# A change to a kernel

A Trainium2 kernel in raw Bass. Each change is traced through the code before it is run; then its result is given, and at the end why.

## The inputs

From the reference program:

~~~python
kernel_name = 'mk_gnn_preln_d2_gnn_r8_5d20ee'
~~~

The reference program's inputs, by name, type and shape:

~~~text
x: float32 [6250, 48]
src: int32 [200000]
dst: int32 [200000]
edge_attr_40: float32 [200000, 40]
edge_weight: float32 [200000]
node_type_119: int32 [6250]
node_vec: float32 [6250]
L0_gnn_Wq: float32 [4, 48, 48]
L0_gnn_gq: float32 [4, 48]
L0_gnn_bq: float32 [4, 48]
L0_gnn_Wk: float32 [4, 48, 48]
L0_gnn_gk: float32 [4, 48]
L0_gnn_bk: float32 [4, 48]
L0_gnn_Wm: float32 [4, 48, 48]
L0_gnn_Wu: float32 [4, 96, 48]
L0_gnn_go: float32 [4, 48]
L0_gnn_bo: float32 [4, 48]
L0_gnn_F1W: float32 [40, 48]
L0_gnn_F1b: float32 [48]
L0_gnn_F2W: float32 [48, 48]
L0_gnn_F2b: float32 [48]
L0_gnn_gn: float32 [48]
L0_gnn_bn: float32 [48]
L0_gnn_emb: float32 [119, 32]
L0_gnn_adapt: float32 [32, 32]
~~~

## The kernel

This version passes the check below. Parts that the changes do not touch are left out, as marked.

~~~python
from contextlib import ExitStack
import concourse.bass as bass
from concourse import mybir
F32, BF16, FP8, I32 = mybir.dt.float32, mybir.dt.bfloat16, mybir.dt.float8e4, mybir.dt.int32
ALU, ACT, AX = mybir.AluOpType, mybir.ActivationFunctionType, mybir.AxisListType
ds = bass.ds
N, E, H, RBF, L, G, NELEM = 6250, 200000, 48, 40, 4, 32, 119
CUT, KSTEP, ALPHA = 6.0, 5, 0.8
P = 128
NB = -(-N // P)
TAIL = N - (NB - 1) * P
NPAD = NB * P
CAP = P
EP = 125
ET = E // EP
NS = 8
SC = ET // NS
JB = 10
CELLS = NB * NB
GRID = CELLS * P
NOV = E // P
F_SRC, F_DST, F_W, F_BS, F_BD, RW = 40, 41, 42, 43, 44, 45
GC = 7
NG = NB // GC
KW = H + 1
DW = 2 * H + 1
GW = H + 1 + G
BIG = 1e30
HALF_PI = 1.5707963267948966
ENGINES = ("sync", "tensor", "vector", "scalar", "gpsimd")
def build(nc, x, src, dst, edge_attr_40, edge_weight, node_type_119, node_vec, Wq, gq, bq, Wk, gk, bk, Wm, Wu, go,
          bo, F1W, F1b, F2W, F2b, gn, bn, emb, adapt, out, debug=None):
    REC = nc.dram_tensor("edge_records", (GRID + NOV * P, RW), F32)
    OHD = nc.dram_tensor("one_hots", (NB, NG, P, 3 * GC * P // 4), F32)
    ADJ = nc.dram_tensor("adjacency", (NB, P, NB * P), BF16)
    rec_rows = REC[0:GRID, :].rearrange("(b p c) w -> b p (c w)", p=P, c=NB)
    rec_extra = REC[GRID:GRID + NOV * P, :].rearrange("(j p) w -> j p w", p=P)
    adj_groups = ADJ[:, :, :].rearrange("b s e -> s b e")
    ctx = ExitStack()
    with ctx:
        def sem(name):
            return ctx.enter_context(nc.semaphore(name))
        order, turn, absorb = sem("order"), sem("turn"), sem("absorb")
        s_load, s_edges, s_pe, s_dve, s_rank, s_idx = (sem(n) for n in
            ("prep_load", "edge_loads", "prep_pe", "prep_dve", "rank_done", "slots_done"))
        s_asm = sem("records_assembled")
        s_scat = [sem(f"records_scattered_{k}") for k in range(10)]
        s_hpe, s_hdve = sem("hist_pe"), sem("hist_dve")
        s_aload = [sem(f"adj_loaded_{k}") for k in range(2)]
        s_apes, s_afold = sem("adj_multiplied"), sem("adj_folded")
        def scope():
            return ExitStack()
        def sb(stack, name, shape, dt=F32):
            return stack.enter_context(nc.sbuf_tensor(name, shape, dt))
        X = sb(ctx, "X", [P, NB, H])
        HN = sb(ctx, "HN", [P, NB, H])
        ACC = sb(ctx, "ACC", [P, NB, KW])
        SMAX = sb(ctx, "SMAX", [P, NB])
        DEG = sb(ctx, "DEG", [P, NB])
        MULT = sb(ctx, "MULT", [P, NB])
        LOGM = sb(ctx, "LOGM", [P, NB])
        STAT = sb(ctx, "STAT", [P, 4, NB])
        iota_f = sb(ctx, "iota_f", [P, P])
        iota_i = sb(ctx, "iota_i", [P, P], I32)
        part_f = sb(ctx, "part_f", [P, 1])
        part_i = sb(ctx, "part_i", [P, 1], I32)
        ident = sb(ctx, "ident", [P, P])
        ident8 = sb(ctx, "ident8", [P, P], FP8)
        ones8 = sb(ctx, "ones8", [P, 1], FP8)
        ones_row = sb(ctx, "ones_row", [1, P])
        half_pi = sb(ctx, "half_pi", [P, 1])
        zero1 = sb(ctx, "zero1", [P, 1])
        LP = sb(ctx, "LP", [P, 6, L, H])
        GN = sb(ctx, "GN", [P, 2, H])
        WQK = sb(ctx, "WQK", [H, L, 2 * H])
        WM = sb(ctx, "WM", [H, L, H])
        WU = sb(ctx, "WU", [H, L, 2, H])
        F1 = sb(ctx, "F1", [RBF, H])
        F1B = sb(ctx, "F1B", [H, 1])
        F2 = sb(ctx, "F2", [H, H])
        F2B = sb(ctx, "F2B", [1, H])
        n_extra = sb(ctx, "n_extra", [1, 1], I32)
        psum = ctx.enter_context(nc.psum_tensor("psum", [P, 8 * 512], F32))
        def bank(b, n=1):
            return psum[:, b * 512:(b + n) * 512]
        with scope() as st:
            src_i, dst_i = sb(st, "src_i", [EP, ET], I32), sb(st, "dst_i", [EP, ET], I32)
            tmp_i = sb(st, "tmp_i", [EP, ET], I32)
# ... lines 89 to 108 left out
            rec_out = sb(st, "rec_out", [EP, 2, NS, 5, RW])
            zeros = sb(st, "zeros", [P, NB * RW])
        ze_tab = sb(ctx, "ze_tab", [P, NB, 2 * G])
        with scope() as st:
            z_row = sb(st, "z_row", [NELEM, NPAD], I32)
            z_hot = sb(st, "z_hot", [NELEM, NPAD])
            EMB = sb(st, "EMB", [NELEM, 2 * G])
            embT = sb(st, "embT", [G, NELEM])
            adapt_sb = sb(st, "adapt_sb", [G, G])
        with scope() as st:
            TD = sb(st, "TD", [P, 3, NB, DW], BF16)
            TS = sb(st, "TS", [P, 3, NB, KW], BF16)
            with scope() as s2:
                HT = sb(s2, "HT", [H, NPAD])
                AT = sb(s2, "AT", [H, NPAD])
                W1 = sb(s2, "W1", [P, NB, DW])
                W2 = sb(s2, "W2", [P, NB, DW])
            with scope() as s2:
                rec = sb(s2, "rec", [P, GC, RW])
                td_row = sb(s2, "td_row", [P, 3, DW], BF16)
                ts_row = sb(s2, "ts_row", [P, 3, KW], BF16)
                oh = sb(s2, "oh", [P, NG, 3, GC, P], FP8)
                oh_d = sb(s2, "oh_d", [P, GC, P], FP8)
                os32 = sb(s2, "os32", [P, GC, P])
                adj_out = sb(s2, "adj_out", [P, GC, P], BF16)
                attrT = sb(s2, "attrT", [RBF, GC * P])
                act1 = sb(s2, "act1", [H, GC * P])
                src_e = sb(s2, "src_e", [P, GC, G])
                gate = sb(s2, "gate", [P, GC, H])
                cw = sb(s2, "cw", [P, 3, GC])
                val = sb(s2, "val", [P, GC, KW])
                xk = sb(s2, "xk", [P, GC, KW])
                runmax = sb(s2, "runmax", [P, P])
                rowmax = sb(s2, "rowmax", [P, 4])
                smax3 = sb(s2, "smax3", [P, 3], BF16)
                S = sb(s2, "S", [P, NB])
                ES = sb(s2, "ES", [P, 2, NB])
                HE = sb(s2, "HE", [P, NB, H])
                VAL = sb(s2, "VAL", [P, NB, KW])
        with scope() as st:
            AJ = sb(st, "AJ", [P, 2, NB, 4 * P], BF16)
            dinv = sb(st, "dinv", [P, NB])
            g_f = sb(st, "g_f", [P, NB, H])
            g_r = sb(st, "g_r", [P, NB, H])
            g3 = sb(st, "g3", [P, NB, 3, H], BF16)
            mm = sb(st, "mm", [P, NB, H])
            rec_l = sb(st, "rec_l", [P, RW])
            ohs_l, ohd_l, ohsT_l = (sb(st, n, [P, P]) for n in ("ohs_l", "ohd_l", "ohsT_l"))
            val_l = sb(st, "val_l", [P, H])
        block = ctx.enter_context(nc.Block())
        def program(name, e):
            count = [0]
            def serial(steps, wait_last=False):
                for who, fn, inc in steps:
                    if who == name:
                        e.wait_ge(order, count[0])
                        fn(e).then_inc(order, inc)
                    count[0] += inc
            def barrier():
                for who in ENGINES:
                    if who == name:
                        e.wait_ge(order, count[0])
                        e.drain().then_inc(order, 1)
                    count[0] += 1
                e.wait_ge(order, count[0])
            turns = e.alloc_register("turns_" + name)
            e.reg_mov(turns, 1)
            if name == "sync":
                e.sem_inc(turn, 1)
            def in_turn(steps):
                off = 0
                for who, fn, inc in steps:
                    if who == name:
                        e.wait_ge(turn, e.snap(turns, min_val=1, max_val=1 << 29) + off)
                        e.sem_inc(absorb, 1)
                        fn(e).then_inc(turn, inc)
                    off += inc
                e.reg_add(turns, turns, off)
            def in_turn_end():
                e.wait_ge(turn, e.snap(turns, min_val=1, max_val=1 << 29))
                e.sem_inc(absorb, 1)
            def sy(fn): return ("sync", fn, 16)
            def po(fn): return ("gpsimd", fn, 1)
            def v(fn): return ("vector", fn, 1)
            def a(fn): return ("scalar", fn, 1)
            def t(fn): return ("tensor", fn, 1)
            def many(fns):
                def run(e):
                    for f in fns:
                        last = f(e)
                    return last
                return run
            def bc(ap, shape):
                return ap.broadcast_to(shape)
            def load_all():
                flat = lambda w: w.rearrange("l h -> (l h)").partition_broadcast(P)
# ... lines 205 to 214 left out
                def mult_main(e):
                    with nc.allow_non_contiguous_dma(reason="one column of node values per block"):
                        return e.dma_start(MULT[:, 0:NB - 1], node_vec[0:(NB - 1) * P].rearrange("(b p) -> p b", p=P))
# ... lines 218 to 243 left out
            def count_cells():
# ... lines 245 to 266 left out
                HG = NS
                groups = ET // HG
                iota49 = lambda n: iota_f[0:EP, 0:NB].unsqueeze(1).broadcast_to([EP, n, NB])
                if name == "vector":
                    e.tensor_scalar(iota_f[:, :], iota_f[:, :], 1.0, None, ALU.subtract).then_inc(s_hdve, 1)
                    e.wait_ge(s_hdve, 1)
                    for g in range(groups):
# ... lines 274 to 276 left out
                        e.tensor_tensor(one_bs[:, g % 2], iota49(HG), bs_f[:, c0:c0 + HG].unsqueeze(2).broadcast_to([EP, HG, NB]), ALU.is_equal)
                        e.tensor_tensor(one_bd[:, g % 2], iota49(HG), bd_f[:, c0:c0 + HG].unsqueeze(2).broadcast_to([EP, HG, NB]), ALU.is_equal).then_inc(s_hdve, 1)
                    e.wait_ge(s_hpe, groups)
                if name == "tensor":
                    for g in range(groups):
                        e.wait_ge(s_hdve, g + 2)
                        for k in range(HG):
                            c = g * HG + k
                            s, i = c // SC, c % SC
                            last = e.matmul(bank(0)[0:NB, s * NB:(s + 1) * NB], one_bs[:, g % 2, k, :], one_bd[:, g % 2, k, :],
                                            start=i == 0, stop=i == SC - 1)
                        last.then_inc(s_hpe, 1)
                tot, over, chunks, before = cell[:, 0], cell[:, 1], cell[:, 2], cell[:, 3]
                steps = [
# ... lines 291 to 312 left out
            def extra_count():
                e.wait_ge(order, count[0])
                e.sem_inc(absorb, 1)
                return e.value_load(n_extra[0:1, 0:1], min_val=0, max_val=NOV)
            def fill_extra():
                barrier()
                n = extra_count()
                with e.If(n > 0):
                    with e.Fori(0, n) as j:
                        in_turn([sy(lambda e: e.dma_start(rec_extra[ds(j, 1), :, :].rearrange("o p w -> (o p) w"), zeros[:, 0:RW]))])
                    in_turn_end()
                barrier()
            def place_edges():
                ITER = SC
# ... lines 327 to 331 left out
                def scattered(i):
                    e.wait_ge(s_scat[i % 10], 16 * NS * (i // 10 + 1))
                at4 = lambda ps, s, w, tot=4: (s // 4) * 512 + (s % 4) * w
                if name == "sync":
                    for b in range(ITER // JB):
                        if b:
                            e.wait_ge(s_asm, 2 * b)
                        e.dma_start(attr_in[:, :, :, :].rearrange("p s i r -> p s (i r)"),
                                    attr[:, :, b * JB * RBF:(b + 1) * JB * RBF]).then_inc(s_edges, 16)
                if name == "scalar":
                    for b in range(ITER // JB):
                        e.wait_ge(s_edges, 16 * (b + 1))
                        for h in range(2):
# ... lines 345 to 348 left out
                            for k in range(5):
                                j = 5 * h + k
                                e.copy(rec_out[:, n % 2, :, k, 0:RBF], attr_in[:, :, j, :])
                                last = e.copy(rec_out[:, n % 2, :, k, RBF:RW], fields_s[:, :, b * JB + j, :])
                            last.then_inc(s_asm, 1)
                if name == "tensor":
                    for i in range(ITER):
                        if i:
                            e.wait_ge(s_rank, i)
                        for s in range(NS):
# ... lines 359 to 361 left out
                            last = e.transpose(bsT[0:NB, o:o + EP], bs_f[:, col:col + 1].broadcast_to([EP, NB]), ident_e)
                        last.then_inc(s_pe, 1)
                        e.wait_ge(s_dve, 2 * i + 1)
                        for s in range(NS):
                            e.matmul(hist_ps[0:NB, s * NB:(s + 1) * NB], one_bs[:, i % 2, s, :], one_bd[:, i % 2, s, :], start=True, stop=True)
                        for s in range(NS):
                            o = at4(None, s, 2 * NB)
                            last = e.matmul(found_ps[0:EP, o:o + 2 * NB], one_bsT[:, s, :], base[:, s, :, :].rearrange("p a b -> p (a b)"), start=True, stop=True)
                        last.then_inc(s_pe, 1)
                if name == "vector":
                    iota49 = iota_f[0:EP, 0:NB].unsqueeze(1).broadcast_to([EP, NS, NB])
                    for i in range(ITER):
# ... lines 374 to 379 left out
                        for h in range(2):
                            last = e.tensor_scalar(one_bsT[:, 4 * h:4 * h + 4, :].rearrange("p s e -> p (s e)"), bsT[0:NB, h * 512:h * 512 + 4 * EP],
                                                   part_f[0:NB, 0:1], None, ALU.is_equal)
                        last.then_inc(s_dve, 1)
                        for s in range(NS):
                            o = at4(None, s, EP)
                            last = e.scalar_tensor_tensor(junk[:, s, :], keyT[0:EP, o:o + EP], key_f[:, s * SC + i:s * SC + i + 1], lower[:, :],
                                                          ALU.is_equal, ALU.mult, accum_out=rank[:, s:s + 1])
                        last.then_inc(s_rank, 1)
                        e.wait_ge(s_pe, 2 * i + 2)
                        for h in range(2):
# ... lines 391 to 394 left out
                        c = [0]
                        def link(ins):
                            c[0] += 1
                            ins.then_inc(s_load, 1)
                            e.wait_ge(s_load, 6 * i + c[0])
                        link(e.tensor_reduce(found[:, :, :], look[:, :, :, :], AX.X, ALU.add))
# ... lines 401 to 408 left out
                if name == "gpsimd":
                    for i in range(ITER):
                        e.wait_ge(s_idx, i + 1)
                        e.wait_ge(s_asm, i // 5 + 1)
                        for s in range(NS):
                            e.indirect_dma_start(REC[:, :], bass.IndirectOffsetOnAxis(ap=slot_i[:, i % 4, s:s + 1], axis=0),
                                                 rec_out[:, (i // 5) % 2, s, i % 5, :], None).then_inc(s_scat[i % 10], 16)
                    for i in range(ITER - 10, ITER):
                        scattered(i)
                barrier()
                serial([v(lambda e: e.tensor_scalar(iota_f[:, :], iota_f[:, :], 1.0, None, ALU.add))])
            def wide(ap, w=H):
                return ap.unsqueeze(2).broadcast_to([P, NB, w])
            def every(ap, w=H):
                return ap.unsqueeze(1).broadcast_to([P, NB, w])
            def normalise(to, of, tmp, g=None, b=None):
                mean, var = STAT[:, 0, :], STAT[:, 1, :]
                steps = [
# ... lines 427 to 440 left out
            def split(parts, of, rest):
                return [
                    a(lambda e: e.copy(parts[0], of)),
                    v(lambda e: e.tensor_tensor(rest, of, parts[0], ALU.subtract)),
                    a(lambda e: e.copy(parts[1], rest)),
                    v(lambda e: e.tensor_tensor(parts[2], rest, parts[1], ALU.subtract)),
                ]
            def transposed(to, of):
                steps = []
                for b0 in range(0, NB, 16):
                    n = min(16, NB - b0)
                    steps += [
                        t(many([lambda e, b0=b0, k=k: e.transpose(bank(0, 4)[0:H, k * P:(k + 1) * P], of[:, b0 + k, 0:H], ident[:, :])
                                for k in range(n)])),
                        a(lambda e, b0=b0, n=n: e.copy(to[:, b0 * P:(b0 + n) * P], bank(0, 4)[0:H, 0:n * P])),
                    ]
                return steps
# ... lines 458 to 498 left out
            def after_gate():
                tot = STAT[:, 2, :]
                serial([
                    v(lambda e: e.tensor_scalar(tot, ACC[:, :, H], 1e-8, None, ALU.max)),
                    v(lambda e: e.reciprocal(STAT[:, 3, :], tot)),
                    v(lambda e: e.tensor_tensor(W1[:, :, 0:H], ACC[:, :, 0:H], wide(STAT[:, 3, :]), ALU.mult)),
                    v(lambda e: e.tensor_tensor(W1[:, :, 0:H], W1[:, :, 0:H], HN[:, :, :], ALU.add)),
                    *normalise(HN[:, :, :], W1[:, :, 0:H], W2[:, :, 0:H], GN[:, 0, :], GN[:, 1, :]),
                ])
# ... lines 508 to 550 left out
            def one(ap):
                return ap
            def bd_of(bd, k, n=1):
                return slice(bd + k, bd + k + n) if isinstance(bd, int) else ds(bd, n)
            def build_one_hots(n, ohg):
                spots = bank(0, 2)
                where = lambda f: rec[:, 0:n, f:f + 1].broadcast_to([P, n, P])
                iotas = iota_f[:, :].unsqueeze(1).broadcast_to([P, n, P])
                flip = lambda of: t(many([lambda e, c=c: e.matmul(spots[:, c * P:(c + 1) * P], of[:, c, :], ident8[:, :], start=True, stop=True) for c in range(n)]))
                take = lambda k: a(lambda e: e.activation(ohg[:, k, 0:n, :], spots[:, 0:n * P].rearrange("p (c e) -> p c e", c=n), ACT.Copy, saturate=False))
                return [
                    v(lambda e: e.tensor_tensor(ohg[:, 2, 0:n, :], iotas, where(F_SRC), ALU.is_equal, saturate=False)),
                    v(lambda e: e.tensor_tensor(oh_d[:, 0:n, :], iotas, where(F_DST), ALU.is_equal, saturate=False)),
                    flip(ohg[:, 2, :, :]), take(0), flip(oh_d[:, :, :]), take(1),
                ]
            def gather(n, spot, hot, rows, width):
                return t(many([lambda e, c=c, k=k: e.matmul(spot(c), hot[:, c, :], rows(c, k)[:, 0:width], start=k == 0, stop=k == 2)
                               for c in range(n) for k in range(3)]))
            def stage_src(bs, w=KW):
                return v(lambda e: e.tensor_copy(ts_row[:, :, 0:w], TS[:, :, ds(bs, 1), 0:w].rearrange("p k o w -> p k (o w)")))
            def stage_dst(bd, w=DW):
                return v(lambda e: e.tensor_copy(td_row[:, :, 0:w], TD[:, :, ds(bd, 1), 0:w].rearrange("p k o w -> p k (o w)")))
            def dst_rows(bd):
                return (lambda c, k: TD[:, k, bd + c, :]) if isinstance(bd, int) else (lambda c, k: td_row[:, k, :])
            src_rows = lambda c, k: ts_row[:, k, :]
            def scatter(n, hots, vals, spot):
                return t(many([lambda e, c=c: e.matmul(spot, hots[:, c, :], vals[:, c, :], start=c == 0, stop=c == n - 1) for c in range(n)]))
            d_spot = lambda c: bank(2, 2)[:, c * P:c * P + DW]
            d_all = lambda n: bank(2, 2)[:, 0:GC * P].rearrange("p (c w) -> p c w", w=P)[:, 0:n, :]
            q_spot = lambda c: bank(4)[:, c * KW:(c + 1) * KW]
            q_all = lambda n, w=KW: bank(4)[:, 0:n * KW].rearrange("p (c w) -> p c w", w=KW)[:, :, 0:w]
            def gate_values(n, ohg, bs, bd):
                both = range(0, n * P, 512)
                return [
# ... lines 585 to 610 left out
                ]
            def degrees(n, bd):
                return [
                    t(many([lambda e, c=c: e.matmul(bank(7)[:, c:c + 1], oh_d[:, c, :], ones8[:, :], start=True, stop=True) for c in range(n)])),
                    v(lambda e: e.tensor_tensor(DEG[:, bd_of(bd, 0, n)], DEG[:, bd_of(bd, 0, n)], bank(7)[:, 0:n], ALU.add)),
                ]
            def adjacency(ohg, bs, g):
                return [
                    t(many([lambda e, c=c: e.matmul(bank(0, 2)[:, c * P:(c + 1) * P], ohg[:, 2, c, :], oh_d[:, c, :], start=True, stop=True) for c in range(GC)])),
                    a(lambda e: e.copy(adj_out[:, :, :], bank(0, 2)[:, 0:GC * P].rearrange("p (c e) -> p c e", c=GC))),
                    sy(lambda e: e.dma_start(ADJ[ds(bs, 1), :, g * GC * P:(g + 1) * GC * P].rearrange("o p w -> (o p) w"),
                                             adj_out[:, :, :].rearrange("p c e -> p (c e)"))),
                    sy(lambda e: e.dma_start(OHD[ds(bs, 1), g, :, :].rearrange("o p w -> (o p) w"), ohg.rearrange("p k c e -> p (k c e)").bitcast(F32))),
                ]
            def load_rec(bs, g):
                return sy(lambda e: e.dma_start(rec[:, :, :].rearrange("p c w -> p (c w)"),
                                                rec_rows[ds(bs, 1), :, g * GC * RW:(g + 1) * GC * RW].rearrange("o p w -> (o p) w")))
            def extra_chunks(body):
                barrier()
                n = extra_count()
                with e.If(n > 0):
                    with e.Fori(0, n) as j:
                        in_turn([sy(lambda e: e.dma_start(rec[:, 0, :], rec_extra[ds(j, 1), :, :].rearrange("o p w -> (o p) w")))])
                        in_turn_end()
                        bs = e.value_load(rec[0:1, 0, F_BS:F_BS + 1].bitcast(I32), min_val=0, max_val=NB - 1)
                        bd = e.value_load(rec[0:1, 0, F_BD:F_BD + 1].bitcast(I32), min_val=0, max_val=NB - 1)
                        in_turn([(who, lambda e: e.drain(), 1) for who in ENGINES])
                        in_turn(body(bs, bd))
                    in_turn_end()
                barrier()
            def gate_pass():
                barrier()
                with e.Fori(0, NB) as bs:
                    in_turn([stage_src(bs, G)])
                    for g in range(NG):
                        ohg = oh[:, g]
                        in_turn([load_rec(bs, g), *build_one_hots(GC, ohg), *adjacency(ohg, bs, g), *degrees(GC, g * GC), *gate_values(GC, ohg, bs, g * GC)])
                in_turn_end()
                extra_chunks(lambda bs, bd: [stage_src(bs, G), stage_dst(bd, GW), *build_one_hots(1, oh[:, 0]), *degrees(1, bd), *gate_values(1, oh[:, 0], bs, bd)])
            def scores(n, ohg, bs, bd, to):
                return [
                    gather(n, d_spot, ohg[:, 1], dst_rows(bd), DW),
                    gather(n, q_spot, ohg[:, 0], src_rows, KW),
                    v(lambda e: e.scalar_tensor_tensor(xk[:, 0:n, 0:RBF], rec[:, 0:n, 0:RBF], 0.1, d_all(n)[:, :, 0:RBF], ALU.mult, ALU.add)),
                    v(lambda e: e.tensor_copy(xk[:, 0:n, RBF:KW], d_all(n)[:, :, RBF:KW])),
                    v(lambda e: e.tensor_tensor(xk[:, 0:n, :], xk[:, 0:n, :], q_all(n), ALU.mult)),
                    v(lambda e: e.tensor_reduce(to, xk[:, 0:n, :], AX.X, ALU.add)),
                ]
            def running_max(n, hots, score):
                return [a(lambda e: e.activation(os32[:, 0:n, :], hots[:, 0:n, :], ACT.Copy, bias=-BIG, scale=BIG))] + [
                    v(lambda e, c=c: e.scalar_tensor_tensor(runmax[:, :], os32[:, c, :], score(c), runmax[:, :], ALU.add, ALU.max)) for c in range(n)]
            def row_max(bs):
                return [
                    t(lambda e: e.transpose(bank(6)[:, 0:P], runmax[:, :], ident[:, :])),
                    v(lambda e: e.tensor_reduce(rowmax[:, 0:1], bank(6)[:, 0:P], AX.X, ALU.max)),
                    v(lambda e: e.tensor_tensor(SMAX[:, ds(bs, 1)], SMAX[:, ds(bs, 1)], rowmax[:, 0:1], ALU.max)),
                ]
            def weights(n, hot, bs, score, es):
                r = rowmax
                return [
                    v(lambda e: e.tensor_copy(r[:, 0:1], SMAX[:, ds(bs, 1)])),
                    v(lambda e: e.tensor_copy(smax3[:, 0:1], r[:, 0:1])),
                    v(lambda e: e.tensor_tensor(r[:, 1:2], r[:, 0:1], smax3[:, 0:1], ALU.subtract)),
                    v(lambda e: e.tensor_copy(smax3[:, 1:2], r[:, 1:2])),
                    v(lambda e: e.tensor_tensor(smax3[:, 2:3], r[:, 1:2], smax3[:, 1:2], ALU.subtract)),
                    t(many([lambda e, c=c: e.matmul(bank(6)[:, 3 * c:3 * c + 3], hot(c), smax3[:, :], start=True, stop=True) for c in range(n)])),
                    v(lambda e: e.tensor_reduce(es[:, 0, 0:n], bank(6)[:, 0:3 * n].rearrange("p (c k) -> p c k", k=3), AX.X, ALU.add)),
                    v(lambda e: e.tensor_tensor(es[:, 0, 0:n], score, es[:, 0, 0:n], ALU.subtract)),
                    v(lambda e: e.tensor_scalar(es[:, 0, 0:n], es[:, 0, 0:n], 20.0, None, ALU.min)),
                    a(lambda e: e.activation(es[:, 1, 0:n], es[:, 0, 0:n], ACT.Exp)),
                ]
            def extra_max(bs, bd):
                return [stage_src(bs), stage_dst(bd), *build_one_hots(1, oh[:, 0]), *scores(1, oh[:, 0], bs, bd, S[:, 0:1]),
                        v(lambda e: e.memset(runmax[:, :], -BIG)),
                        *running_max(1, oh[:, 0, 2], lambda c: S[:, 0:1]), *row_max(bs)]
            def extra_sum(bs, bd):
                return [stage_src(bs), stage_dst(bd), *build_one_hots(1, oh[:, 0]), *scores(1, oh[:, 0], bs, bd, S[:, 0:1]),
                        *weights(1, lambda c: oh[:, 0, 0, 0, :], bs, S[:, 0:1], ES[:, :, :]),
                        v(lambda e: e.tensor_scalar(VAL[:, 0, 0:H], d_spot(0)[:, KW:DW], ES[:, 1, 0:1], None, ALU.mult)),
                        v(lambda e: e.tensor_copy(VAL[:, 0, H:KW], ES[:, 1, 0:1])),
                        a(lambda e: e.copy(os32[:, 0, :], oh[:, 0, 2, 0, :])),
                        scatter(1, os32, VAL, bank(7)[:, 0:KW]),
                        v(lambda e: e.tensor_tensor(ACC[:, ds(bs, 1), :], ACC[:, ds(bs, 1), :], bank(7)[:, 0:KW].unsqueeze(1), ALU.add))]
            def attention_pass():
                extra_chunks(extra_max)
                with e.Fori(0, NB) as bs:
                    in_turn([v(lambda e: e.memset(runmax[:, :], -BIG)), stage_src(bs)])
                    for g in range(NG):
                        ohg = oh[:, g]
                        c0 = g * GC
                        in_turn([
                            load_rec(bs, g),
                            sy(lambda e, ohg=ohg, g=g: e.dma_start(ohg.rearrange("p k c e -> p (k c e)").bitcast(F32), OHD[ds(bs, 1), g, :, :].rearrange("o p w -> (o p) w"))),
                            *scores(GC, ohg, bs, c0, S[:, c0:c0 + GC]),
                            a(lambda e, c0=c0: e.copy(HE[:, c0:c0 + GC, :], d_all(GC)[:, :, KW:DW])),
                            *running_max(GC, ohg[:, 2], lambda c, c0=c0: S[:, c0 + c:c0 + c + 1]),
                        ])
                    in_turn([
                        *row_max(bs),
                        *weights(NB, lambda c: oh[:, c // GC, 0, c % GC, :], bs, S[:, :], ES[:, :, :]),
                        v(lambda e: e.tensor_tensor(VAL[:, :, 0:H], HE[:, :, :], ES[:, 1, :].unsqueeze(2).broadcast_to([P, NB, H]), ALU.mult)),
                        v(lambda e: e.tensor_copy(VAL[:, :, H:KW], ES[:, 1, :].unsqueeze(2))),
                    ])
                    for g in range(NG):
                        in_turn([
                            a(lambda e, g=g: e.copy(os32[:, :, :], oh[:, g, 2, :, :])),
                            t(many([lambda e, g=g, c=c: e.matmul(bank(7)[:, 0:KW], os32[:, c, :], VAL[:, g * GC + c, :],
                                                                 start=g + c == 0, stop=g * GC + c == NB - 1) for c in range(GC)])),
                        ])
                    in_turn([v(lambda e: e.tensor_tensor(ACC[:, ds(bs, 1), :], ACC[:, ds(bs, 1), :], bank(7)[:, 0:KW].unsqueeze(1), ALU.add))])
                in_turn_end()
                extra_chunks(extra_sum)
            def spread_setup():
                serial([
                    v(lambda e: e.tensor_tensor(X[:, :, :], X[:, :, :], HN[:, :, :], ALU.add)),
                    *normalise(HN[:, :, :], X[:, :, :], mm[:, :, :]),
                    v(lambda e: e.tensor_scalar(HN[:, :, :], HN[:, :, :], 0.0, None, ALU.max)),
                    a(lambda e: e.activation(STAT[:, 0, :], DEG[:, :], ACT.Sqrt)),
                    v(lambda e: e.reciprocal(dinv[:, :], STAT[:, 0, :])),
                    v(lambda e: e.tensor_tensor(g_f[:, :, :], HN[:, :, :], wide(dinv[:, :]), ALU.mult)),
                ])
            tiles = [(b, min(4, NB - b)) for b in range(0, NB, 4)]
            def spread_extra(bs, bd):
                hot = lambda to, f: v(lambda e: e.tensor_tensor(to[:, :], iota_f[:, :], rec_l[:, f:f + 1].broadcast_to([P, P]), ALU.is_equal))
                return [
                    hot(ohs_l, F_SRC), hot(ohd_l, F_DST),
                    t(lambda e: e.transpose(bank(4)[:, 0:P], ohs_l[:, :], ident[:, :])),
                    a(lambda e: e.copy(ohsT_l[:, :], bank(4)[:, 0:P])),
                    v(lambda e: e.tensor_copy(val_l[:, :], g_f[:, ds(bs, 1), :].rearrange("p o h -> p (o h)"))),
                    t(lambda e: e.matmul(bank(5)[:, 0:H], ohsT_l[:, :], val_l[:, :], start=True, stop=True)),
                    a(lambda e: e.copy(val_l[:, :], bank(5)[:, 0:H])),
                    t(lambda e: e.matmul(bank(6)[:, 0:H], ohd_l[:, :], val_l[:, :], start=True, stop=True)),
                    v(lambda e: e.tensor_tensor(mm[:, ds(bd, 1), :], mm[:, ds(bd, 1), :], bank(6)[:, 0:H].unsqueeze(1), ALU.add)),
                ]
            def spread_extra_chunks():
                barrier()
                n = extra_count()
                with e.If(n > 0):
                    with e.Fori(0, n) as j:
                        in_turn([sy(lambda e: e.dma_start(rec_l[:, :], rec_extra[ds(j, 1), :, :].rearrange("o p w -> (o p) w")))])
                        in_turn_end()
                        bs = e.value_load(rec_l[0:1, F_BS:F_BS + 1].bitcast(I32), min_val=0, max_val=NB - 1)
                        bd = e.value_load(rec_l[0:1, F_BD:F_BD + 1].bitcast(I32), min_val=0, max_val=NB - 1)
                        in_turn([(who, lambda e: e.drain(), 1) for who in ENGINES])
                        in_turn(spread_extra(bs, bd))
                    in_turn_end()
                barrier()
            def spread_step(k):
                serial(split([g3[:, :, j, :] for j in range(3)], g_f[:, :, :], g_r[:, :, :]))
                barrier()
                for i, (b0, nb) in enumerate(tiles):
# ... lines 762 to 766 left out
                    if name == "tensor":
# ... lines 768 to 770 left out
                        for c in range(nb):
                            spot = bank(2 * (n % 2), 2)[:, c * 256:c * 256 + 3 * H]
                            for bs in range(NB):
                                last = e.matmul(spot, AJ[:, n % 2, bs, c * P:(c + 1) * P], g3[:, bs, :, :].rearrange("p k h -> p (k h)"),
                                                start=bs == 0, stop=bs == NB - 1)
                        last.then_inc(s_apes, 1)
                    if name == "vector":
                        e.wait_ge(s_apes, n + 1)
                        spots = bank(2 * (n % 2), 2).rearrange("p (c w) -> p c w", w=256)[:, 0:nb, 0:3 * H]
                        e.tensor_reduce(mm[:, b0:b0 + nb, :], spots.rearrange("p c (k h) -> p c h k", k=3), AX.X, ALU.add).then_inc(s_afold, 1)
                spread_extra_chunks()
                serial([
# ... lines 783 to 788 left out
            def store():
                serial([
                    v(lambda e: e.tensor_tensor(X[:, :, :], X[:, :, :], mm[:, :, :], ALU.add)),
                    sy(lambda e: e.dma_start(out[0:(NB - 1) * P, :].rearrange("(b p) h -> p b h", p=P), X[:, 0:NB - 1, :])),
                    sy(lambda e: e.dma_start(out[(NB - 1) * P:N, :], X[0:TAIL, NB - 1, :])),
                ])
# ... lines 795 to 831 left out
def kernel(x, src, dst, edge_attr_40, edge_weight, node_type_119, node_vec, L0_gnn_Wq, L0_gnn_gq, L0_gnn_bq, L0_gnn_Wk,
# ... lines 833 to 846 left out
    args = {name: nc.dram_tensor(f"in_{name}", a.shape, mybir.dt.from_np(a.dtype), kind="ExternalInput").ap()
            for name, a in arrays.items()}
    out = nc.dram_tensor("out", (N, H), F32, kind="ExternalOutput").ap()
# ... lines 850 to 853 left out
~~~

## The check

Each version is built for the chip and then run in the instruction-level simulator with its race detector on. The run must end, and the outputs must be finite and agree with the reference within bounds. A version can fail by a data race, a semaphore race, a deadlock, NaN or inf, wrong values, a read of memory that it has not written, or a refusal by the build. The simulator fills memory that was never written with NaN and refuses most reads of bytes that still belong to an earlier tile.

## Change 1, to the kernel above

~~~diff
--- before.py
+++ after.py
@@ -48,6 +48,31 @@
         s_hpe, s_hdve = sem("hist_pe"), sem("hist_dve")
         s_aload = [sem(f"adj_loaded_{k}") for k in range(2)]
         s_apes, s_afold = sem("adj_multiplied"), sem("adj_folded")
+        class Rows:
+            def __init__(self, name, each, owner):
+                self.sem, self.each, self.owner = sem(name), each, owner
+        gathered = Rows("cells_gathered", NG, "tensor")
+        flipped = Rows("maxima_flipped", 1, "tensor")
+        max_gathered = Rows("maxima_gathered", 1, "tensor")
+        summed = Rows("cells_summed", NG, "tensor")
+        dve_link = Rows("dve_link", 2 * NG, "vector")
+        multiplied = Rows("scores_multiplied", NG, "vector")
+        maxed = Rows("cells_maxed", NG, "vector")
+        combined = Rows("maxima_combined", 1, "vector")
+        row_maxed = Rows("row_maximum", 2, "vector")
+        folded = Rows("maxima_folded", 1, "vector")
+        added = Rows("row_added", 1, "vector")
+        carried = Rows("features_carried", NG, "scalar")
+        masked = Rows("masks_ready", NG, "scalar")
+        raised = Rows("weights_raised", 1, "scalar")
+        widened = Rows("one_hots_widened", NG, "scalar")
+        staged = Rows("source_rows_staged", 1, "gpsimd")
+        parted = Rows("maxima_parted", 4, "gpsimd")
+        bounded = Rows("scores_bounded", 2, "gpsimd")
+        weighted = Rows("values_weighted", NG, "gpsimd")
+        all_rows = [gathered, flipped, max_gathered, summed, dve_link, multiplied, maxed, combined, row_maxed, folded,
+                    added, carried, masked, raised, widened, staged, parted, bounded, weighted]
+        s_cells = [[sem(f"cells_loaded_{p}_{g}") for g in range(NG)] for p in range(2)]
         def scope():
             return ExitStack()
         def sb(stack, name, shape, dt=F32):
@@ -141,10 +166,23 @@
                 runmax = sb(s2, "runmax", [P, P])
                 rowmax = sb(s2, "rowmax", [P, 4])
                 smax3 = sb(s2, "smax3", [P, 3], BF16)
-                S = sb(s2, "S", [P, NB])
-                ES = sb(s2, "ES", [P, 2, NB])
-                HE = sb(s2, "HE", [P, NB, H])
-                VAL = sb(s2, "VAL", [P, NB, KW])
+                S1 = sb(s2, "S1", [P, 1])
+                ES = sb(s2, "ES", [P, 2, 1])
+                V1 = sb(s2, "V1", [P, 1, KW])
+            with scope() as s2:
+                cells = sb(s2, "cells", [P, 2, NG, 3, GC, P], FP8)
+                recs = sb(s2, "recs", [P, 2, NG, GC, RW])
+                values = sb(s2, "values", [P, 2, NB, KW])
+                mask = sb(s2, "mask", [P, 2, GC, P])
+                wide_hot = sb(s2, "wide_hot", [P, 2, GC, P])
+                xks = sb(s2, "xks", [P, 2, GC, KW])
+                score = sb(s2, "score", [P, 2, NB])
+                slot_max = sb(s2, "slot_max", [P, GC, P])
+                slot_top = sb(s2, "slot_top", [P, P])
+                top = sb(s2, "top", [P, 4])
+                top3 = sb(s2, "top3", [P, 3], BF16)
+                edge_top = sb(s2, "edge_top", [P, 3, NB])
+                ts2 = sb(s2, "ts2", [P, 2, 3, KW], BF16)
         with scope() as st:
             AJ = sb(st, "AJ", [P, 2, NB, 4 * P], BF16)
             dinv = sb(st, "dinv", [P, NB])
@@ -175,6 +213,18 @@
             e.reg_mov(turns, 1)
             if name == "sync":
                 e.sem_inc(turn, 1)
+            row = e.alloc_register("row_" + name)
+            e.reg_mov(row, 2)
+            loads = [e.alloc_register(f"loads_{k}_{name}") for k in range(2)]
+            for k in range(2):
+                e.reg_mov(loads[k], 0)
+            for r in all_rows:
+                if r.owner == name:
+                    e.sem_inc(r.sem, 2 * r.each)
+            def of_row(what, c, back=0, plain=True):
+                e.wait_ge(what.sem, e.snap(row, min_val=2, max_val=1 << 20) * what.each + (c - back * what.each))
+                if plain:
+                    e.sem_inc(absorb, 1)
             def in_turn(steps):
                 off = 0
                 for who, fn, inc in steps:
@@ -680,45 +730,181 @@
                     a(lambda e: e.activation(es[:, 1, 0:n], es[:, 0, 0:n], ACT.Exp)),
                 ]
             def extra_max(bs, bd):
-                return [stage_src(bs), stage_dst(bd), *build_one_hots(1, oh[:, 0]), *scores(1, oh[:, 0], bs, bd, S[:, 0:1]),
+                return [stage_src(bs), stage_dst(bd), *build_one_hots(1, oh[:, 0]), *scores(1, oh[:, 0], bs, bd, S1[:, 0:1]),
                         v(lambda e: e.memset(runmax[:, :], -BIG)),
-                        *running_max(1, oh[:, 0, 2], lambda c: S[:, 0:1]), *row_max(bs)]
+                        *running_max(1, oh[:, 0, 2], lambda c: S1[:, 0:1]), *row_max(bs)]
             def extra_sum(bs, bd):
-                return [stage_src(bs), stage_dst(bd), *build_one_hots(1, oh[:, 0]), *scores(1, oh[:, 0], bs, bd, S[:, 0:1]),
-                        *weights(1, lambda c: oh[:, 0, 0, 0, :], bs, S[:, 0:1], ES[:, :, :]),
-                        v(lambda e: e.tensor_scalar(VAL[:, 0, 0:H], d_spot(0)[:, KW:DW], ES[:, 1, 0:1], None, ALU.mult)),
-                        v(lambda e: e.tensor_copy(VAL[:, 0, H:KW], ES[:, 1, 0:1])),
+                return [stage_src(bs), stage_dst(bd), *build_one_hots(1, oh[:, 0]), *scores(1, oh[:, 0], bs, bd, S1[:, 0:1]),
+                        *weights(1, lambda c: oh[:, 0, 0, 0, :], bs, S1[:, 0:1], ES[:, :, :]),
+                        v(lambda e: e.tensor_scalar(V1[:, 0, 0:H], d_spot(0)[:, KW:DW], ES[:, 1, 0:1], None, ALU.mult)),
+                        v(lambda e: e.tensor_copy(V1[:, 0, H:KW], ES[:, 1, 0:1])),
                         a(lambda e: e.copy(os32[:, 0, :], oh[:, 0, 2, 0, :])),
-                        scatter(1, os32, VAL, bank(7)[:, 0:KW]),
+                        scatter(1, os32, V1, bank(7)[:, 0:KW]),
                         v(lambda e: e.tensor_tensor(ACC[:, ds(bs, 1), :], ACC[:, ds(bs, 1), :], bank(7)[:, 0:KW].unsqueeze(1), ALU.add))]
+            def attention_row(b, p, now=True, then=True):
+                sl = lambda r: slice(r, r + 1) if isinstance(r, int) else ds(r, 1)
+                q = 1 - p
+                buf = lambda g: (p + g) % 2
+                D = lambda g, c: bank(2 * buf(g), 2)[:, c * P:c * P + DW]
+                Dall = lambda g: bank(2 * buf(g), 2)[:, 0:GC * P].rearrange("p (c w) -> p c w", w=P)
+                Q = lambda g, c: bank(4 + buf(g))[:, c * KW:(c + 1) * KW]
+                Qall = lambda g: bank(4 + buf(g))[:, 0:GC * KW].rearrange("p (c w) -> p c w", w=KW)
+                cols = lambda g: slice(g * GC, (g + 1) * GC)
+                if name == "sync" and now:
+                    for g in range(NG):
+                        of_row(widened, g + 1, back=2)
+                        e.dma_start(cells[:, p, g].rearrange("p k c e -> p (k c e)").bitcast(F32),
+                                    OHD[sl(b), g, :, :].rearrange("o p w -> (o p) w")).then_inc(s_cells[p][g], 16)
+                        e.dma_start(recs[:, p, g].rearrange("p c w -> p (c w)"),
+                                    rec_rows[sl(b), :, g * GC * RW:(g + 1) * GC * RW].rearrange("o p w -> (o p) w")).then_inc(s_cells[p][g], 16)
+                if name == "tensor":
+                    def gathers(g):
+                        if g == 0:
+                            of_row(staged, 1)
+                        if g >= 2:
+                            of_row(multiplied, g - 1)
+                            of_row(carried, g - 1)
+                        else:
+                            of_row(multiplied, g - 1 + NG, back=1)
+                            of_row(carried, g - 1 + NG, back=1)
+                        e.wait_ge(s_cells[p][g], e.snap(loads[p], min_val=0, max_val=1 << 16) * 32 + 32)
+                        e.sem_inc(absorb, 1)
+                        for c in range(GC):
+                            for k in range(3):
+                                e.matmul(D(g, c), cells[:, p, g, 1, c, :], TD[:, k, g * GC + c, :], start=k == 0, stop=k == 2)
+                        for c in range(GC):
+                            for k in range(3):
+                                last = e.matmul(Q(g, c), cells[:, p, g, 0, c, :], ts2[:, p, k, :], start=k == 0, stop=k == 2)
+                        last.then_inc(gathered.sem, 1)
+                    def flip():
+                        of_row(combined, 1, back=1)
+                        e.transpose(bank(6)[:, 0:P], slot_top[:, :], ident[:, :]).then_inc(flipped.sem, 1)
+                    def gather_max():
+                        of_row(parted, 4, back=1)
+                        for c in range(NB):
+                            last = e.matmul(bank(6)[:, P + 3 * c:P + 3 * c + 3], cells[:, q, c // GC, 0, c % GC, :], top3[:, :], start=True, stop=True)
+                        last.then_inc(max_gathered.sem, 1)
+                    def sums(g):
+                        if g == 0:
+                            of_row(added, 1, back=2)
+                        of_row(widened, g + 1, back=1)
+                        of_row(weighted, g + 1, back=1)
+                        for c in range(GC):
+                            last = e.matmul(bank(7)[:, 0:KW], wide_hot[:, g % 2, c, :], values[:, q, g * GC + c, :],
+                                            start=g + c == 0, stop=g * GC + c == NB - 1)
+                        last.then_inc(summed.sem, 1)
+                    plan = [(gathers, 0), (flip,), (gathers, 1), (gather_max,), (gathers, 2), (gathers, 3), (sums, 0), (sums, 1),
+                            (gathers, 4), (sums, 2), (sums, 3), (gathers, 5), (sums, 4), (sums, 5), (gathers, 6), (sums, 6)]
+                    for f, *x in plan:
+                        if now if f is gathers else then:
+                            f(*x)
+                if name == "vector":
+                    links = [0]
+                    def link(ins):
+                        links[0] += 1
+                        ins.then_inc(dve_link.sem, 1)
+                        of_row(dve_link, links[0], plain=False)
+                    def score_cells(g):
+                        of_row(gathered, g + 1)
+                        x1, x2 = xks[:, 0], xks[:, 1]
+                        e.scalar_tensor_tensor(x1[:, :, 0:RBF], recs[:, p, g, :, 0:RBF], 0.1, Dall(g)[:, :, 0:RBF], ALU.mult, ALU.add)
+                        link(e.tensor_copy(x1[:, :, RBF:KW], Dall(g)[:, :, RBF:KW]))
+                        ins = e.tensor_tensor(x2, x1, Qall(g), ALU.mult)
+                        ins.then_inc(multiplied.sem, 1)
+                        of_row(multiplied, g + 1, plain=False)
+                        link(e.tensor_reduce(score[:, p, cols(g)], x2, AX.X, ALU.add))
+                    def max_cells(g):
+                        of_row(masked, g + 1)
+                        for c in range(GC):
+                            s1 = score[:, p, g * GC + c:g * GC + c + 1]
+                            if g == 0:
+                                last = e.tensor_scalar(slot_max[:, c, :], mask[:, buf(g), c, :], s1, None, ALU.add)
+                            else:
+                                last = e.scalar_tensor_tensor(slot_max[:, c, :], mask[:, buf(g), c, :], s1, slot_max[:, c, :], ALU.add, ALU.max)
+                        last.then_inc(maxed.sem, 1)
+                    def take_max():
+                        of_row(flipped, 1, back=1)
+                        e.tensor_reduce(top[:, 0:1], bank(6)[:, 0:P], AX.X, ALU.max).then_inc(row_maxed.sem, 1)
+                        of_row(row_maxed, 1, back=1, plain=False)
+                        e.tensor_tensor(top[:, 1:2], top[:, 0:1], SMAX[:, sl(b - 1)], ALU.max).then_inc(row_maxed.sem, 1)
+                    def fold_max():
+                        of_row(max_gathered, 1, back=1)
+                        e.tensor_reduce(edge_top[:, 0, :], bank(6)[:, P:P + 3 * NB].rearrange("p (c k) -> p c k", k=3), AX.X, ALU.add).then_inc(folded.sem, 1)
+                    def add_row():
+                        of_row(summed, NG, back=1)
+                        e.tensor_tensor(ACC[:, sl(b - 1), :], ACC[:, sl(b - 1), :], bank(7)[:, 0:KW].unsqueeze(1), ALU.add).then_inc(added.sem, 1)
+                    for g in range(NG):
+                        if now:
+                            score_cells(g)
+                            max_cells(g)
+                        if g == 0 and then:
+                            take_max()
+                        if g == 1 and then:
+                            fold_max()
+                    if then:
+                        add_row()
+                    if now:
+                        of_row(maxed, NG, plain=False)
+                        e.tensor_reduce(slot_top[:, :], slot_max[:, :, :].rearrange("p c n -> p n c"), AX.X, ALU.max).then_inc(combined.sem, 1)
+                if name == "scalar":
+                    def carry(g):
+                        if g == 0:
+                            of_row(summed, NG, back=2)
+                        of_row(multiplied, g + 1)
+                        e.copy(values[:, p, cols(g), 0:H], Dall(g)[:, :, KW:DW]).then_inc(carried.sem, 1)
+                    def mask_cells(g):
+                        of_row(gathered, g + 1)
+                        if g >= 2:
+                            of_row(maxed, g - 1)
+                        else:
+                            of_row(maxed, g - 1 + NG, back=1)
+                        e.activation(mask[:, buf(g), :, :], cells[:, p, g, 2, :, :], ACT.Copy, bias=-BIG, scale=BIG).then_inc(masked.sem, 1)
+                    def raise_weights():
+                        of_row(bounded, 2, back=1)
+                        e.activation(values[:, q, :, H:KW], edge_top[:, 2, :].unsqueeze(2), ACT.Exp).then_inc(raised.sem, 1)
+                    def widen(g):
+                        if g >= 2:
+                            of_row(summed, g - 1, back=1)
+                        else:
+                            of_row(summed, g - 1 + NG, back=2)
+                        e.copy(wide_hot[:, g % 2, :, :], cells[:, q, g, 2, :, :]).then_inc(widened.sem, 1)
+                    both = lambda g: [(mask_cells, g + 1), (carry, g)]
+                    plan = [(mask_cells, 0), *both(0), *both(1), (raise_weights,), *both(2), (widen, 0), (widen, 1),
+                            *both(3), (widen, 2), (widen, 3), *both(4), (widen, 4), (widen, 5), *both(5), (widen, 6), (carry, 6)]
+                    for f, *x in plan:
+                        if now if f in (carry, mask_cells) else then:
+                            f(*x)
+                if name == "gpsimd":
+                    def chained(what, c, ins):
+                        ins.then_inc(what.sem, 1)
+                        of_row(what, c, back=1, plain=True)
+                    if now:
+                        of_row(gathered, NG, back=2)
+                        e.tensor_copy(ts2[:, p, :, :], TS[:, :, sl(b), :].rearrange("p k o w -> p k (o w)")).then_inc(staged.sem, 1)
+                    if then:
+                        of_row(row_maxed, 2, back=1)
+                        e.tensor_copy(SMAX[:, sl(b - 1)], top[:, 1:2])
+                        chained(parted, 1, e.tensor_copy(top3[:, 0:1], top[:, 1:2]))
+                        chained(parted, 2, e.tensor_tensor(top[:, 2:3], top[:, 1:2], top3[:, 0:1], ALU.subtract))
+                        chained(parted, 3, e.tensor_copy(top3[:, 1:2], top[:, 2:3]))
+                        e.tensor_tensor(top3[:, 2:3], top[:, 2:3], top3[:, 1:2], ALU.subtract).then_inc(parted.sem, 1)
+                        of_row(folded, 1, back=1)
+                        chained(bounded, 1, e.tensor_tensor(edge_top[:, 1, :], score[:, q, :], edge_top[:, 0, :], ALU.subtract))
+                        e.tensor_scalar(edge_top[:, 2, :], edge_top[:, 1, :], 20.0, None, ALU.min).then_inc(bounded.sem, 1)
+                        of_row(raised, 1, back=1)
+                        for g in range(NG):
+                            e.tensor_tensor(values[:, q, cols(g), 0:H], values[:, q, cols(g), 0:H],
+                                            values[:, q, cols(g), H:KW].broadcast_to([P, GC, H]), ALU.mult).then_inc(weighted.sem, 1)
+                if now:
+                    e.reg_add(row, row, 1)
+                    e.reg_add(loads[p], loads[p], 1)
             def attention_pass():
                 extra_chunks(extra_max)
-                with e.Fori(0, NB) as bs:
-                    in_turn([v(lambda e: e.memset(runmax[:, :], -BIG)), stage_src(bs)])
-                    for g in range(NG):
-                        ohg = oh[:, g]
-                        c0 = g * GC
-                        in_turn([
-                            load_rec(bs, g),
-                            sy(lambda e, ohg=ohg, g=g: e.dma_start(ohg.rearrange("p k c e -> p (k c e)").bitcast(F32), OHD[ds(bs, 1), g, :, :].rearrange("o p w -> (o p) w"))),
-                            *scores(GC, ohg, bs, c0, S[:, c0:c0 + GC]),
-                            a(lambda e, c0=c0: e.copy(HE[:, c0:c0 + GC, :], d_all(GC)[:, :, KW:DW])),
-                            *running_max(GC, ohg[:, 2], lambda c, c0=c0: S[:, c0 + c:c0 + c + 1]),
-                        ])
-                    in_turn([
-                        *row_max(bs),
-                        *weights(NB, lambda c: oh[:, c // GC, 0, c % GC, :], bs, S[:, :], ES[:, :, :]),
-                        v(lambda e: e.tensor_tensor(VAL[:, :, 0:H], HE[:, :, :], ES[:, 1, :].unsqueeze(2).broadcast_to([P, NB, H]), ALU.mult)),
-                        v(lambda e: e.tensor_copy(VAL[:, :, H:KW], ES[:, 1, :].unsqueeze(2))),
-                    ])
-                    for g in range(NG):
-                        in_turn([
-                            a(lambda e, g=g: e.copy(os32[:, :, :], oh[:, g, 2, :, :])),
-                            t(many([lambda e, g=g, c=c: e.matmul(bank(7)[:, 0:KW], os32[:, c, :], VAL[:, g * GC + c, :],
-                                                                 start=g + c == 0, stop=g * GC + c == NB - 1) for c in range(GC)])),
-                        ])
-                    in_turn([v(lambda e: e.tensor_tensor(ACC[:, ds(bs, 1), :], ACC[:, ds(bs, 1), :], bank(7)[:, 0:KW].unsqueeze(1), ALU.add))])
-                in_turn_end()
+                attention_row(0, 0, then=False)
+                with e.Fori(0, (NB - 1) // 2) as i:
+                    attention_row(i * 2 + 1, 1)
+                    attention_row(i * 2 + 2, 0)
+                attention_row(NB, 1, now=False)
                 extra_chunks(extra_sum)
             def spread_setup():
                 serial([
~~~

### Trace

1. Hunks in order.
- Hunk 1: 19 `Rows` semaphores with a count per row (`each`) and 14 `s_cells` semaphores.
- Hunk 2: `S`, `HE`, `VAL` removed; `S1`, small `ES`, `V1` added; a new scope holds `cells`, `recs`, `values`, `mask`, `wide_hot`, `xks`, `score`, `slot_max`, `slot_top`, `top`, `top3`, `edge_top`, `ts2`.
- Hunk 3: registers `row` = 2 and `loads` = 0, an initial credit of `2 * each`, and `of_row`.
- Hunk 4: renames in the extra chunks; `attention_row` replaces the serial loop, using banks 0–3 (D), 4–5 (Q), 6, 7.

2. Space, bytes per partition. New scope: cells 37632, recs 17640, values 19208, mask 7168, wide_hot 7168, xks 2744, slot_max 3584, the rest about 2100: about 97 KB. TD 28518 and TS 14406; ze_tab 12544; X, HN, ACC 28420; constants about 14 KB. The total is near 195 KB against about 213 KB, so it fits.

3. Counter arithmetic. With r = b + 2 in `row`, `of_row(what, c, back)` waits for `(r - back)*each + c`. The credit `2*each` means count c of row b is reached at `(b+2)*each + c`, provided the counter counts from row 0. The call `attention_row(0, 0, then=False)` issues no "then" work; call b = 1 (r = 3) does it for row 0 and waits with back=1 for `2*each + c`. This matches: `flipped` goes 2 → 3, and `take_max` waits (3−1)·1+1 = 3. The last call (b = 49, now=False) has r = 51 and does row 48's tail without raising `row`. A later layer therefore starts with r = 51, both counter kinds hold 51·each, and its back=1 and back=2 waits are met at once, behind the barriers of `extra_chunks`. `loads[0]` gains 25 and `loads[1]` 24 per pass, matching 32 per row on `s_cells[p][g]`.

4. Is there a deadlock in a steady call? Tensor `gathers(0)` needs `staged` (gpsimd's first instruction, waiting on `gathered` of row b−2). `flip` needs `combined` of the previous call. Vector: score(0), max(0) (needs mask 0, which needs gathered 1), `take_max` (flip). Tensor `gathers(1)` needs `multiplied` and `carried` count 7 of row b−1, already issued. `gather_max` needs `parted`, after `row_maxed`. Vector score(1), max(1) need scalar mask(1), issued after mask(0), needing gathered 2. `fold_max` follows. Scalar `raise_weights` comes after carry(1), needs `bounded`, which needs `folded`; `fold_max` needs only mask(1). Scalar `both(1)` issues mask(2), needing gathered 3: `gathers(2)` needs carried 1, issued before mask(2). After raise: mask(3) needs gathers(3), which needs carried 2, issued. sums(0), sums(1) need widen 0, 1, after carry(2), which needs multiplied 3. widen(2) needs summed 1, after mask(4) and carry(3); mask(4) needs gathers(4), after sums(1). widen(4) follows mask(5), needing gathers(5) after sums(3), which needs widen 3, issued. The pattern repeats through widen(6), sums(6), `add_row`. No cycle.

5. D and Q double buffers. `buf(g) = (p+g)%2`; with NG = 7 odd, the last group of row b−1 (q, g = 6) uses buffer q, and group 0 of row b uses p, so alternation runs across rows. `gathers(0)` waits count `g-1+NG` = 6 of row b−1, i.e. group 5, buffer (q+5)%2 = p: the right reader. Vector reads D before `multiplied`; scalar `carry` waits `of_row(multiplied, g + 1)`, so the two engines are kept apart on the D banks. D spots c·128 to c·128+97 stay inside a bank; Q uses 343 columns. Groups with `start=k == 0` run one after another, so none clears an open group.

6. Bank 6. `flip` writes columns 0:128, `gather_max` writes 128:275. `gather_max` waits `parted`, which follows `take_max`'s read. The next `flip` waits `combined` of the call before, issued on vector after `fold_max` and after waited links. Bank 7: sums(0) waits `added` back=2, the previous `add_row`. Both are ordered.

7. Loads into `cells[:, p, g]` and `recs[:, p, g]` for row b wait `of_row(widened, g + 1, back=2)`: widen(g) of row b−2, done in call b−1. Readers of that slot: the tensor gathers of row b−2 and vector's `recs` read (both before carry on scalar in call b−2), `mask_cells`, `gather_max` over all groups (before folded → bounded → raised, which precedes widen 0 on scalar). The reader set is covered. The two DMAs share one semaphore but the wait is for the full 32.

8. `values[:, p]`: carry(0) waits `summed` 7 back=2, the last sums of row b−2. `raise_weights` writes `values[:, q, :, H:KW]`; its last earlier readers are row b−3's sums, waited by carry(0) in the earlier call. Gpsimd's multiply reads `values[:, q, cols(g), 0:H]`, written by carry of row b−1 on scalar; `raised` is a later scalar instruction. `wide_hot[g % 2]`: widen(0) waits summed 6 of the earlier row, which is sums(5), buffer 1. Buffer 0 was last read by sums(6), count 7, since 6 % 2 = 0 and this index does not include p. This is a suspect, tested next.

9. widen(0) in call b waits `(r-2)*7 + 6`. Is sums(6) of call b−1 ordered by another wait? On scalar, carry(0) of call b comes earlier in the plan and waits `of_row(summed, NG, back=2)` = (r−2)·7+7, exactly sums(6). That closes it when `now` holds. In the last call, `now=False`, carry is skipped. The scalar then runs `raise_weights`, waiting `bounded`, after `folded`, after vector's `fold_max`, after `max_gathered` on tensor. That matmul is issued after sums(6) of call 48, and the Trainium skill (PSUM — Partial Sum Buffer) states that matmuls start and complete in program order. Vector also waited `summed` 7 in `add_row` of call 48 before `fold_max`. The chain orders it.

10. Vector same-engine hazards. In `score_cells`, `x1[:, :, 0:RBF]` is written without its own increment, but `link` on the following copy is waited before the read. `score` is linked before `max_cells`. `max_cells(g)` reads `slot_max[:, c]` written in max_cells(g−1); between them `score_cells(g)` waits on three later vector instructions. The final reduce waits `maxed`. max_cells(0) of the next row overwrites `slot_max` after linked waits. `slot_top` is rewritten at the end of call b, after `take_max` waited `flipped`. `top[:, 0:1]` is linked by `row_maxed`.

11. Gpsimd. `score[:, q]` is read in call b; vector rewrites it in call b+1 after gathered, which follows sums needing `weighted`. `top[:, 1:2]` is rewritten only after the next flip, behind `gather_max` and `parted`. The `SMAX` copy has no increment, but `parted` 1 follows and is waited; it touches one column, read again only after the barrier. `ts2[:, p]` waits `gathered` 7 of row b−2. No gpsimd operand lies in PSUM. `TS[:, :, sl(b), :]` and `SMAX[:, sl(b - 1)]` use register offsets on gpsimd; the Trainium skill gives no rule either way.

12. Scope aliasing. `cells` overlaps `rec` and `oh`, and the passes are separated by barriers; every new name is written by DMA or engine before its read, and `Dall` reads only columns 0:97. `extra_sum` rewrites `ts_row`, `oh`, `rec` before use. `layer_update` and `layer_tables` are partly left out.

13. Semaphore waits on partial counts each have one incrementing engine, in order. Values match the old code: `max(top, SMAX)`, three-part split, clamp at 20, exp, sum.

14. Weighing: no cycle and no unordered access emerged. The riskiest access is widen(0) into `wide_hot[:, 0]`, whose own wait is one short; `of_row(summed, NG, back=2)` in carry(0), and the `add_row` chain in the last call, close it. Residual risk lies in build checks on register expressions and in the detector's treatment of in-order completion. The forecast is a pass.

Verdict before the run: it passes the check (chance of passing: 57 in 100).

### Result

The version passed the check.

## Why change 1 passed

A near version failed with a data race:

~~~text
PsumBankConflict: PSUM bank conflict (core 0): DVE READ(psum) and the earlier Activation READ(psum) both use PSUM bank 0, partitions 0-31, and nothing orders them: the earlier instruction is Activation instruction #2838 and engine DVE is only synchronized with Activation instructions through #2837.
Prior Instruction I-53028 : ACT TensorCopy out=[dt.float32@values_set:[[4802, 128], [49, 7], [1, 48]]] in=[dt.float32@psum_set+49:[[4096, 128], [128, 7], [1, 48]]]  update:S[features_carried]++1
[cut]
~~~

From that version to this one:

~~~diff
--- before.py
+++ after.py
@@ -56,5 +56,5 @@
         max_gathered = Rows("maxima_gathered", 1, "tensor")
         summed = Rows("cells_summed", NG, "tensor")
-        dve_link = Rows("dve_link", 3 * NG, "vector")
+        dve_link = Rows("dve_link", 2 * NG, "vector")
         multiplied = Rows("scores_multiplied", NG, "vector")
         maxed = Rows("cells_maxed", NG, "vector")
@@ -847,13 +847,12 @@
                         of_row(maxed, NG, plain=False)
                         e.tensor_reduce(slot_top[:, :], slot_max[:, :, :].rearrange("p c n -> p n c"), AX.X, ALU.max).then_inc(combined.sem, 1)
-                        for _ in range(dve_link.each - links[0]):
-                            e.sem_inc(dve_link.sem, 1)
                 if name == "scalar":
                     def carry(g):
                         if g == 0:
                             of_row(summed, NG, back=2)
-                        of_row(gathered, g + 1)
+                        of_row(multiplied, g + 1)
                         e.copy(values[:, p, cols(g), 0:H], Dall(g)[:, :, KW:DW]).then_inc(carried.sem, 1)
                     def mask_cells(g):
+                        of_row(gathered, g + 1)
                         if g >= 2:
                             of_row(maxed, g - 1)
@@ -870,7 +869,7 @@
                             of_row(summed, g - 1 + NG, back=2)
                         e.copy(wide_hot[:, g % 2, :, :], cells[:, q, g, 2, :, :]).then_inc(widened.sem, 1)
-                    both = lambda g: [(carry, g), (mask_cells, g)]
-                    plan = [*both(0), *both(1), (raise_weights,), *both(2), (widen, 0), *both(3), (widen, 1), (widen, 2),
-                            *both(4), (widen, 3), (widen, 4), *both(5), (widen, 5), *both(6), (widen, 6)]
+                    both = lambda g: [(mask_cells, g + 1), (carry, g)]
+                    plan = [(mask_cells, 0), *both(0), *both(1), (raise_weights,), *both(2), (widen, 0), (widen, 1),
+                            *both(3), (widen, 2), (widen, 3), *both(4), (widen, 4), (widen, 5), *both(5), (widen, 6), (carry, 6)]
                     for f, *x in plan:
                         if now if f in (carry, mask_cells) else then:
~~~

The most fragile place is the D buffer in PSUM. `score_cells` on VectorE and `carry` on ScalarE both read `Dall(g)`, at disjoint columns (0:49 and 49:97 of each spot) of the same two banks. The Trainium skill, "PSUM — Partial Sum Buffer", states the deciding rule: two engines on one bank and quadrant at once collide, reads against reads and disjoint columns included. The message applies the same rule.

In the near version `carry` waited `of_row(gathered, g + 1)`, the signal that also releases `score_cells`, so nothing ordered the two readers. The message's prior instruction is `carry`'s copy: it reads `psum_set+49`, which is `KW`, writes `values`, and increments `features_carried`. The DVE instruction is cut; it is likely one of the `Dall(g)` reads in `score_cells`.

Here `carry` waits `of_row(multiplied, g + 1)`, raised after both vector reads of `Dall(g)`. In the other direction, the gathers that refill the buffer wait on `carried`, and `score_cells` waits on `gathered`. `mask_cells`, now planned ahead of `carry`, has its own `of_row(gathered, g + 1)`, which covers the load of `cells`. In the original kernel the copy into `HE` was ordered by `in_turn`. The chip behaviour of this version is not run.

The trace in hindsight. Step 5 decided it: "scalar `carry` waits `of_row(multiplied, g + 1)`" is the wait the near version lacked. Step 14 ranked widen(0) as riskiest, while the near run points to the D banks. Step 4's "`fold_max` needs only mask(1)" is false: it also waits `of_row(max_gathered, 1, back=1)`, and no cycle follows from that. Step 12's overlap of `cells` with `rec` and `oh` was a guess at the allocator. The `layer_update` and `layer_tables` that it calls partly left out are named in no printed line, so nothing was checked there. Its claim that `extra_sum` rewrites `rec` is also false: the load in `extra_chunks` does that. The pass settles, for the build and simulator only, the doubts on gpsimd register offsets and on the detector's handling of in-order completion.

To carry over. When a serial sequence is replaced by per-engine waits and ScalarE and VectorE read the same PSUM bank and quadrant, check that one reader is ordered after the other's completion, and not that both are ordered only after the matmul's semaphore, even at disjoint columns. Then check that the next use of the bank waits on the second reader.
